# A change to a kernel

A Trainium2 kernel in Tile for eight cores. Each change is traced through the code before it is run; then its result is given, and at the end why.

## The inputs

From the reference program:

~~~python
kernel_name = 'mk_sandwich_d1_jaxref_r4_604cac'
~~~

The reference program's inputs, by name, type and shape, before any split over the cores:

~~~text
L0_attn_x: bfloat16 [8, 512, 256]
L0_attn_log_A_real: bfloat16 [256, 64]
L0_attn_A_imag: bfloat16 [256, 64]
L0_attn_C_re: bfloat16 [256, 64]
L0_attn_C_im: bfloat16 [256, 64]
L0_attn_log_dt: bfloat16 [256]
L0_attn_D: bfloat16 [256]
L0_attn_ln_w: bfloat16 [256]
L0_attn_ln_b: bfloat16 [256]
L0_ffn_ln_g: bfloat16 [256]
L0_ffn_ln_b: bfloat16 [256]
L0_ffn_rW: bfloat16 [256, 8]
L0_ffn_rb: bfloat16 [8]
L0_ffn_W1: bfloat16 [8, 256, 512]
L0_ffn_b1: bfloat16 [8, 512]
L0_ffn_W2: bfloat16 [8, 512, 256]
L0_ffn_b2: bfloat16 [8, 256]
~~~

## The kernel

This version passes the check below.

~~~python
import contextlib
import numpy as np
import ml_dtypes
from concourse import bass, mybir
F32 = mybir.dt.float32
BF16 = mybir.dt.bfloat16
ALU = mybir.AluOpType
ACT = mybir.ActivationFunctionType
GROUPS = [list(range(8))]
CORES = ("core_a", "core_b", "hbm")
EPS = 1e-5
TWO_PI = 2.0 * np.pi
MAGIC = float(1.5 * 2**23)
def input_shard_spec():
    h = (CORES, None)
    return {
        "L0_attn_x": (CORES, None, None),
        "L0_attn_log_A_real": h,
        "L0_attn_A_imag": h,
        "L0_attn_C_re": h,
        "L0_attn_C_im": h,
        "L0_attn_log_dt": (CORES,),
        "L0_attn_D": (CORES,),
    }
def _bf(a):
    return np.ascontiguousarray(a).astype(ml_dtypes.bfloat16)
def _fwd(pos):
    f = np.arange(128)[None, :].astype(np.float64)
    re = np.cos(TWO_PI * f * pos / 256)
    im = -np.sin(TWO_PI * f * pos / 256)
    im[:, 0] = np.cos(np.pi * pos[:, 0])
    return np.concatenate([re, im], axis=1)
def _c0():
    c = np.zeros((128, 84))
    c[:32, 0:32] = np.eye(32)
    c[:, 32:48] = 32.0 * np.arange(16)
    c[:, 48] = 1.0
    c[:, 49:81] = np.arange(32)
    return _bf(c)
def _cdft():
    m = np.arange(128)[:, None].astype(np.float64)
    f = m
    mt = m.T
    g1 = 2 * np.cos(TWO_PI * f * mt / 256) / 256
    g1[0] = 1.0 / 256
    g2 = -g1
    g2[0] = np.cos(np.pi * mt[0]) / 256
    g3 = -2 * np.sin(TWO_PI * f * mt / 256) / 256
    g3[0] = 0
    return _bf(np.concatenate([_fwd(m), g1, g2, g3, np.eye(128)], axis=1))
def _cph():
    b = np.arange(32)[:, None].astype(np.float64)
    c = np.zeros((64, 4, 256))
    for o in range(4):
        c[:32, o] = _fwd(128.0 + 32 * o + b)
        c[32:, o] = _fwd(32.0 * o + b)
    return _bf(c.reshape(64, 1024))
def kernel(tc, ins, outs):
    nc = tc.nc
    V, S, G, T = nc.vector, nc.scalar, nc.gpsimd, nc.tensor
    I = {k.replace("L0_attn_", "a_").replace("L0_ffn_", "f_"): v for k, v in ins.items()}
    out = outs[0]
    c0_d = nc.inline_tensor(_c0(), name="c0t")
    cd_d = nc.inline_tensor(_cdft(), name="cdft")
    cp_d = nc.inline_tensor(_cph(), name="cph")
    with (
        tc.sbuf_pool(name="sb", bufs=1) as sb,
        tc.sbuf_pool(name="wk", bufs=2) as wk,
        tc.psum_pool(name="psA", bufs=3) as psA,
        tc.psum_pool(name="psB", bufs=2) as psB,
        tc.psum_pool(name="psC", bufs=2) as psC,
        tc.psum_pool(name="psY", bufs=1) as psY,
    ):
        def pa(shape, dt=F32, name="pa"):
            return psA.tile(shape, dt, name=name, tag="A")
        def pb(shape, dt=F32, name="pb"):
            return psB.tile(shape, dt, name=name, tag="B")
        def py(shape, dt=F32, name="py"):
            return psY.tile(shape, dt, name=name, tag="Y")
        def pc(shape, dt=F32, name="pc"):
            return psC.tile(shape, dt, name=name, tag="C")
        def st(shape, dt=F32, name="t"):
            return sb.tile(shape, dt, name=name, tag=name)
        prm = [st([32, 64], BF16, f"prm{i}") for i in range(4)]
        c0 = st([128, 84], BF16, "c0")
        ldt = st([128, 16], BF16, "ldt")
        x = st([128, 4, 256], BF16, "x")
        dd = st([64, 32], BF16, "dd")
        cd = st([128, 768], BF16, "cd")
        cp = st([64, 4, 256], BF16, "cp")
        nc.gpsimd.dma_start(
            out=ldt[:], in_=I["a_log_dt"][:].rearrange("(g d) -> g d", g=2).unsqueeze(1).to_broadcast([2, 64, 16])
        )
        nc.sync.dma_start(out=prm[0][:], in_=I["a_log_A_real"][:, :])
        nc.scalar.dma_start(out=c0[:], in_=c0_d[:, :])
        nc.sync.dma_start(out=prm[1][:], in_=I["a_A_imag"][:, :])
        nc.sync.dma_start(out=prm[2][:], in_=I["a_C_re"][:, :])
        nc.sync.dma_start(out=prm[3][:], in_=I["a_C_im"][:, :])
        nc.gpsimd.dma_start(out=x[:], in_=I["a_x"][0].rearrange("(c p) h -> p c h", p=128))
        nc.sync.dma_start(out=cd[:], in_=cd_d[:, :])
        nc.sync.dma_start(out=cp[:], in_=cp_d[:, :].rearrange("p (o f) -> p o f", o=4))
        nc.sync.dma_start(out=dd[32:33, :], in_=I["a_D"][:].unsqueeze(0))
        lnw = st([128, 256], BF16, "lnw")
        lnb = st([128, 256], BF16, "lnb")
        nc.sync.dma_start(out=lnw[:], in_=I["a_ln_w"][:].partition_broadcast(128))
        nc.sync.dma_start(out=lnb[:], in_=I["a_ln_b"][:].partition_broadcast(128))
        bt = st([36, 128], BF16, "bt")
        nc.sync.dma_start(out=bt[0:32, :], in_=I["f_b1"][:, :].rearrange("e (j p) -> (e j) p", p=128))
        nc.sync.dma_start(out=bt[32:34, :], in_=I["f_ln_g"][:].rearrange("(k p) -> k p", p=128))
        nc.sync.dma_start(out=bt[34:36, :], in_=I["f_ln_b"][:].rearrange("(k p) -> k p", p=128))
        b2 = st([8, 256], BF16, "b2")
        nc.sync.dma_start(out=b2[:], in_=I["f_b2"][:, :])
        rw = st([128, 2, 8], BF16, "rw")
        nc.sync.dma_start(out=rw[:], in_=I["f_rW"][:, :].rearrange("(k p) e -> p k e", p=128))
        rb = st([128, 8], BF16, "rb")
        nc.sync.dma_start(out=rb[:], in_=I["f_rb"][:].partition_broadcast(128))
        w = st([128, 8, 2048], BF16, "w")
        w1 = w[:, :, 0:1024].rearrange("p e (k f) -> p e k f", k=2)
        w2 = w[:, :, 1024:2048].rearrange("p e (j h) -> p e j h", j=4)
        first = 3
        def weights(lo, hi):
            for e in range(lo, hi):
                nc.sync.dma_start(out=w1[:, e], in_=I["f_W1"][e].rearrange("(k p) f -> p k f", p=128))
                nc.sync.dma_start(out=w2[:, e], in_=I["f_W2"][e].rearrange("(j p) h -> p j h", p=128))
        weights(0, first)
        id32 = c0[0:32, 0:32]
        fa = cd[:, 0:256]
        g1, g2, g3, ident = (cd[:, 256 + 128 * i : 384 + 128 * i] for i in range(4))
        halfpi = st([128, 1], name="halfpi")
        V.memset(halfpi[:], TWO_PI / 4)
        mhalf = st([128, 4], name="mhalf")
        V.memset(mhalf[:], -0.5)
        dum = st([128, 4], name="dum")
        order = contextlib.ExitStack()
        ET = mybir.EngineType
        pool_order = contextlib.ExitStack()
        pool_order.enter_context(tc.manual_schedule(engines={ET.Pool}))
        order.enter_context(tc.manual_schedule(engines={ET.DVE, ET.Activation}))
        S.activation(dum[:, 0:1], halfpi[:], ACT.Exp)
        def warm(k, after=None):
            with tc.issue_after(after.ins) if after is not None else contextlib.nullcontext():
                p = pa([128, 256], name="warm")
                for _ in range(k):
                    mm = T.matmul(p[:], lhsT=cd[:, 0:128], rhs=cd[:, 0:256], start=True, stop=True)
            return mm
        last_inv = [None]
        def stats(src, name, n):
            mv = st([128, n, 2], name=name + "mv")
            for i in range(n):
                s6 = wk.tile([128, 6], F32, name=name + "s6", tag="s6", bufs=8)
                V.bn_stats(s6[:], src(i))
                V.bn_aggr(mv[:, i, :], s6[:])
            return mv
        last_pow = [None]
        def rsq(mv, name, n, scale=1.0, eps=EPS):
            r = st([128, n], name=name + "r")
            ve = st([128, n], name=name + "ve")
            V.tensor_scalar(ve[:], mv[:, :, 1], scale, eps, ALU.mult, ALU.add)
            last_pow[0] = G.tensor_tensor(r[:], ve[:], mhalf[:, 0:n], ALU.pow)
            return r
        pT = pc([128, 4, 16], name="pT")
        pT2 = pc([128, 4, 16], name="pT2")
        for i in range(4):
            for g in range(2):
                T.matmul(
                    (pT if i < 2 else pT2)[64 * g : 64 * g + 64, i, :],
                    lhsT=prm[i][:],
                    rhs=id32[:, 16 * g : 16 * g + 16],
                    start=True,
                    stop=True,
                )
        dt = st([128, 16], name="dt")
        S.activation(dt[:], ldt[:], ACT.Exp)
        ea = st([128, 16], name="ea")
        S.activation(ea[:], pT[:, 0, :], ACT.Exp)
        u = st([128, 16], name="u")
        V.scalar_tensor_tensor(u[:], pT[:, 1, :], 1.0 / TWO_PI, dt[:], ALU.mult, ALU.mult)
        dre = st([128, 16], name="dre")
        V.scalar_tensor_tensor(dre[:], ea[:], -1.0, dt[:], ALU.mult, ALU.mult)
        warm(34)
        lo, hi = slice(0, 17), slice(17, 49)
        def outer(eng, dst, src, part):
            n = part.stop - part.start
            eng.tensor_tensor(
                dst[:, :, part],
                src[:].unsqueeze(2).to_broadcast([128, 16, n]),
                c0[:, 32 + part.start : 32 + part.stop].unsqueeze(1).to_broadcast([128, 16, n]),
                ALU.mult,
            )
        t = st([128, 16, 49], name="tph")
        ra = st([128, 16, 49], name="ra")
        E = st([128, 16, 49], name="E")
        rr = st([128, 16, 49], name="rr")
        f = st([128, 16, 49], name="f")
        af = st([128, 16, 49], name="af")
        cs = st([128, 2, 16, 49], name="cs")
        outer(G, ra, dre, hi)
        outer(V, ra, dre, lo)
        c4 = st([128, 3, 16], name="c4")
        S.copy(c4[:, 0, :], pT[:, 1, :])
        S.copy(c4[:, 1:3, :], pT2[:, 2:4, :])
        aimc, cr, ci = (c4[:, i, :] for i in range(3))
        S.activation(E[:, :, lo], ra[:, :, lo], ACT.Exp)
        S.activation(E[:, :, hi], ra[:, :, hi], ACT.Exp)
        for part in (lo, hi):
            outer(V, t, u, part)
        for part in (lo, hi):
            V.tensor_scalar(rr[:, :, part], t[:, :, part], MAGIC, None, ALU.add)
        for part in (lo, hi):
            V.scalar_tensor_tensor(f[:, :, part], rr[:, :, part], MAGIC, t[:, :, part], ALU.subtract, ALU.subtract)
        a2 = st([128, 2, 16], name="a2")
        G.tensor_tensor(a2[:, 0, :], ea[:], ea[:], ALU.mult)
        G.tensor_tensor(a2[:, 1, :], aimc, aimc, ALU.mult)
        den = st([128, 16], name="den")
        G.tensor_tensor(den[:], a2[:, 0, :], a2[:, 1, :], ALU.add)
        inv = st([128, 16], name="inv")
        V.reciprocal(inv[:], den[:])
        q = st([128, 4, 16], name="q")
        G.tensor_tensor(q[:, 0, :], ci, aimc, ALU.mult)
        G.tensor_tensor(q[:, 1, :], cr, ea[:], ALU.mult)
        G.tensor_tensor(q[:, 2, :], ci, ea[:], ALU.mult)
        G.tensor_tensor(q[:, 3, :], cr, aimc, ALU.mult)
        qq = st([128, 2, 16], name="qq")
        G.tensor_tensor(qq[:, 0, :], q[:, 0, :], q[:, 1, :], ALU.subtract)
        G.tensor_tensor(qq[:, 1, :], q[:, 2, :], q[:, 3, :], ALU.add)
        qri = st([128, 2, 16], name="qri")
        G.tensor_tensor(qri[:], qq[:], inv[:].unsqueeze(1).to_broadcast([128, 2, 16]), ALU.mult)
        for part in (lo, hi):
            V.scalar_tensor_tensor(af[:, :, part], f[:, :, part], -1.0, f[:, :, part], ALU.mult, ALU.max)
        turn = -TWO_PI * (1 - 1e-6)
        for part in (lo, hi):
            S.activation(cs[:, 1, :, part], f[:, :, part], ACT.Sin, scale=turn)
            S.activation(cs[:, 0, :, part], af[:, :, part], ACT.Sin, bias=halfpi[:], scale=turn)
        S.activation(dum[:, 2:3], cs[:, 0, 0, 48:49], ACT.Gelu)
        mv1 = st([128, 4, 2], name="mv1")
        def xstats(cs_):
            for c in cs_:
                s6 = wk.tile([128, 6], F32, name="s6", tag="s6", bufs=8)
                V.bn_stats(s6[:], x[:, c, :])
                V.bn_aggr(mv1[:, c, :], s6[:])
        ecs = st([128, 2, 16, 17], name="ecs")
        R = st([128, 2, 16, 2, 32], BF16, "R")
        for c in (1, 0):
            V.tensor_tensor(ecs[:, c], cs[:, c, :, lo], E[:, :, lo], ALU.mult)
        G.tensor_tensor(R[:, 1, :, 0], cs[:, 1, :, hi], E[:, :, hi], ALU.mult)
        S.copy(R[:, 1, :, 1], R[:, 1, :, 0])
        G.tensor_tensor(R[:, 0, 0:10, 0], cs[:, 0, 0:10, hi], E[:, 0:10, hi], ALU.mult)
        nr = ecs[:, 0, :, 16:17].rearrange("p h o -> p o h").to_broadcast([128, 2, 16])
        ni = ecs[:, 1, :, 16:17].rearrange("p h o -> p o h").to_broadcast([128, 2, 16])
        al = st([128, 2, 2, 16], name="al")
        V.tensor_tensor(al[:, 1], ni, qri[:], ALU.mult)
        V.scalar_tensor_tensor(al[:, 0], nr, 1.0, qri[:], ALU.subtract, ALU.mult)
        V.tensor_scalar(al[:], al[:], 2.0, None, ALU.mult)
        ab = st([128, 2, 16], name="ab")
        V.tensor_tensor(ab[:, 0, :], al[:, 0, 0, :], al[:, 1, 1, :], ALU.add)
        V.tensor_tensor(ab[:, 1, :], al[:, 1, 0, :], al[:, 0, 1, :], ALU.subtract)
        V.tensor_tensor(R[:, 0, 10:16, 0], cs[:, 0, 10:16, hi], E[:, 10:16, hi], ALU.mult)
        S.copy(R[:, 0, :, 1], R[:, 0, :, 0])
        m1 = st([128, 2, 16, 16], name="m1")
        m2 = st([128, 2, 16, 16], name="m2")
        for i, m in enumerate((m1, m2)):
            V.tensor_tensor(
                m[:], ecs[:, :, :, 0:16], ab[:, i, :].unsqueeze(1).unsqueeze(3).to_broadcast([128, 2, 16, 16]), ALU.mult
            )
        L = st([128, 2, 16, 16], BF16, "L")
        V.tensor_tensor(L[:, 0], m1[:, 0], m2[:, 1], ALU.subtract)
        V.scalar_tensor_tensor(L[:, 1], m1[:, 1], -1.0, m2[:, 0], ALU.mult, ALU.subtract)
        dd1 = st([64, 32], BF16, "dd1")
        G.tensor_scalar(dd1[32:33, :], dd[32:33, :], 1.0, None, ALU.add)
        kb = st([64, 16, 32], BF16, "kb")
        G.memset(kb[0:32, 0:4, :], 0.0)
        x1 = st([128, 4, 256], BF16, "x1")
        def xnorm(cs_):
            for c in cs_:
                V.tensor_scalar(
                    x1[:, c, :], x[:, c, :], mv1[:, c, 0:1], r1[c // 2][:, c % 2 : c % 2 + 1], ALU.subtract, ALU.mult
                )
        pk = [pc([64, 16, 16], name=f"pk{g}") for g in range(2)]
        for h in range(16):
            for g in range(2):
                rows = slice(64 * g, 64 * g + 64)
                for c in range(2):
                    mm = T.matmul(
                        pk[g][:, h, :],
                        lhsT=R[rows, c, h].rearrange("p g b -> p (g b)"),
                        rhs=L[rows, c, h, :],
                        start=(c == 0),
                        stop=(c == 1),
                    )
                    last_inv[0] = mm
        warm(7, last_inv[0])
        r1 = {}
        def r1s(half):
            cs_ = slice(2 * half, 2 * half + 2)
            r1[half] = rsq(mv1[:, cs_], f"n1{half}", 2)
        xstats((0, 1))
        r1s(0)
        for g in range(2):
            hs = slice(16 * g, 16 * g + 16)
            V.tensor_copy(kb[0:32, 4:16, hs], pk[g][0:32, :, 0:12].rearrange("p h a -> p a h"))
            hs = slice(16 - 16 * g, 32 - 16 * g)
            S.copy(kb[32:64, :, hs], pk[1 - g][32:64].rearrange("p h a -> p a h"))
        pf = [pc([128, 128], name=f"pf{c}") for c in range(2)]
        for c in range(2):
            for o in range(4):
                T.matmul(
                    pf[c][:],
                    lhsT=cp[:, o, c * 128 : c * 128 + 128],
                    rhs=kb[:, o : o + 13 : 4, :],
                    start=(o == 0),
                    stop=False,
                    skip_group_check=True,
                )
            T.matmul(
                pf[c][:, 0:32],
                lhsT=cp[32:33, 0, c * 128 : c * 128 + 128],
                rhs=dd1[32:33, :],
                start=False,
                stop=True,
                skip_group_check=True,
            )
        xf = st([128, 3, 4, 256], BF16, "xf")
        def spectrum(half):
            hs = slice(2 * half, 2 * half + 2)
            for c in range(2):
                p = pc([128, 2, 256], name="pxf")
                last_inv[0] = T.matmul(p[:], lhsT=fa[:, c * 128 : c * 128 + 128], rhs=x1[:, hs, :], start=True, stop=True)
                S.copy(xf[:, c, hs, :], p[:])
            G.tensor_copy(xf[:, 2, hs, :], xf[:, 0, hs, :])
        ks = st([128, 2, 128], BF16, "ks")
        xnorm((0, 1))
        V.tensor_copy(ks[:, 0], pf[0][:])
        S.copy(ks[:, 1], pf[1][:])
        xstats((2, 3))
        vx = st([128, 4], name="vx")
        V.tensor_scalar(vx[:], mv1[:, :, 1], 1.0 + EPS, EPS * EPS, ALU.mult, ALU.add)
        kall = st([128, 8, 256], BF16, "kall")
        with tc.collective(replica_groups=GROUPS, shared_outs=[kall[:]], sems=1) as cc:
            (recv,) = cc.sems
            inc = cc.remote_dma_broadcast_einops(
                kall[:], ks[:].rearrange("p c n -> p (c n)"), remote_sem=recv, repeat="R p f -> S p R f"
            )
            cc.wait_inc(recv, inc, acquire=[kall[:]])
        spectrum(0)
        warm(12, last_inv[0])
        r1s(1)
        xnorm((2, 3))
        S.copy(w[0:1, first:8, 0:2048:1024], kall[0:1, 0 : 8 - first, 0:2])
        weights(first, 8)
        pbt = pa([128, 36], name="pbt")
        T.matmul(pbt[:], lhsT=bt[:], rhs=ident[0:36, 0:36], start=True, stop=True)
        cols = st([128, 36], name="cols")
        S.copy(cols[:], pbt[:])
        kv = kall[:].rearrange("p r (c d h) -> p c d r h", c=2, d=4)
        x2 = st([128, 4, 256], F32, "x2")
        acc = st([128, 4, 256], F32, "acc")
        inverse = ((g1, g2), (g3, g3))
        def conv(c0_, n, bank=py):
            ybox = []
            def yt():
                if not ybox:
                    ybox.append(bank([128, n, 256], name="y"))
                return ybox[0]
            last = c0_ + n - 1
            steps, psteps = [], []
            def products(d, w, c, pr, lo, k):
                (G if d >= 2 else V).tensor_tensor(
                    pr[:, c].rearrange("p n (r h) -> p n r h", r=8),
                    xf[:, w + c, lo : lo + k, :].rearrange("p n (r h) -> p n r h", r=8),
                    kv[:, c, d].unsqueeze(1).to_broadcast([128, k, 8, 32]),
                    ALU.mult,
                )
            def pair(d, w, pr, lo):
                (G if d >= 2 else V).tensor_tensor(
                    pr[:, :, 0].rearrange("p c (r h) -> p c r h", r=8),
                    xf[:, w : w + 2, lo, :].rearrange("p c (r h) -> p c r h", r=8),
                    kv[:, :, d],
                    ALU.mult,
                )
            def invert(d, w, c, pr, k):
                last_inv[0] = T.matmul(
                    yt()[:, n - k : n, :],
                    lhsT=inverse[w][c],
                    rhs=pr[:, c],
                    start=(d == 0 and w == 0 and c == 0),
                    stop=(d == last and w == 1 and c == 1),
                    skip_group_check=True,
                )
            def step(d, w, c, box):
                put = deferred.append if d >= 2 else lambda f: f()
                lo = max(c0_ - d, 0)
                k = last - d - lo + 1
                if c == 0:
                    box.append(wk.tile([128, 2, k, 256], BF16, name="pr", tag=f"pr{k}{d >= 2}", bufs=6))
                pr = box[0]
                if k == 1:
                    if c == 0:
                        pair(d, w, pr, lo)
                        for c_ in range(2):
                            put(lambda c_=c_: invert(d, w, c_, pr, k))
                else:
                    products(d, w, c, pr, lo, k)
                    put(lambda: invert(d, w, c, pr, k))
            for d in range(last + 1):
                k = last - d - max(c0_ - d, 0) + 1
                for w in range(2):
                    box = []
                    for c in range(2 if k > 1 else 1):
                        (psteps if d >= 2 else steps).append(lambda d=d, w=w, c=c, box=box: step(d, w, c, box))
            return yt, steps, psteps
        pending = []
        later, starts, weights_of = {}, {}, {}
        ppending, deferred = [], []
        def pfill(k):
            for _ in range(min(k, len(ppending))):
                ppending.pop(0)()
        def fill(k):
            for _ in range(min(k, len(pending))):
                pending.pop(0)()
        def chain(c0_, n, yt, nm, zT, z_lo=0):
            def moments(src, what):
                mv = st([128, n, 2], name=nm + what + "mv")
                s6 = [wk.tile([128, 6], F32, name=nm + "s6", tag="s6", bufs=8) for _ in range(n)]
                for i in range(n):
                    V.bn_stats(s6[i][:], src(i))
                yield
                for i in range(n):
                    V.bn_aggr(mv[:, i, :], s6[i][:])
                yield
                return mv
            y = yt()
            mv2 = yield from moments(lambda i: y[:, i, :], "n2")
            r2 = rsq(mv2, nm + "n2", n)
            yield
            tt = st([128, n, 256], F32, nm + "tt")
            for i in range(n):
                V.scalar_tensor_tensor(tt[:, i, :], y[:, i, :], mv2[:, i, 0:1], lnw[:], ALU.subtract, ALU.mult)
            yield
            for i in range(n):
                V.scalar_tensor_tensor(tt[:, i, :], tt[:, i, :], r2[:, i : i + 1], lnb[:], ALU.mult, ALU.add)
            yield
            mv3 = yield from moments(lambda i: tt[:, i, :], "n3")
            r3 = rsq(mv3, nm + "n3", n)
            v3 = st([128, n], name=nm + "v3")
            V.tensor_scalar(v3[:], mv3[:, :, 1], 1.0 + EPS, None, ALU.mult)
            yield
            cov = st([128, n], name=nm + "cov")
            c2 = st([128, n], name=nm + "c2")
            for i in range(n):
                junk = wk.tile([128, 256], BF16, name="junk", tag="junk", bufs=2)
                V.scalar_tensor_tensor(
                    junk[:],
                    x[:, c0_ + i, :],
                    mv1[:, c0_ + i, 0:1],
                    tt[:, i, :],
                    ALU.subtract,
                    ALU.mult,
                    accum_out=cov[:, i : i + 1],
                )
            yield
            V.tensor_scalar(c2[:], cov[:], 2.0 * (1.0 + EPS) / 256, None, ALU.mult)
            yield
            ve4 = st([128, n], name=nm + "ve4")
            for i in range(n):
                ri, k = r3[:, i : i + 1], slice(i, i + 1)
                V.scalar_tensor_tensor(v3[:, k], v3[:, k], ri, c2[:, k], ALU.mult, ALU.add)
            yield
            for i in range(n):
                ri, k = r3[:, i : i + 1], slice(i, i + 1)
                V.scalar_tensor_tensor(ve4[:, k], v3[:, k], ri, vx[:, c0_ + i : c0_ + i + 1], ALU.mult, ALU.add)
            r4b = st([128, n], name=nm + "r4b")
            G.tensor_tensor(r4b[:], ve4[:], mhalf[:, 0:n], ALU.pow)
            yield
            xs = st([128, n, 256], F32, nm + "xs")
            m4 = st([128, n], name=nm + "m4")
            for i in range(n):
                ri = r3[:, i : i + 1]
                V.scalar_tensor_tensor(xs[:, i, :], tt[:, i, :], ri, x[:, c0_ + i, :], ALU.mult, ALU.add)
            yield
            for i in range(n):
                ri = r3[:, i : i + 1]
                V.scalar_tensor_tensor(
                    m4[:, i : i + 1], mv3[:, i, 0:1], ri, mv1[:, c0_ + i, 0:1], ALU.mult, ALU.add
                )
            yield
            z0 = st([128, n, 256], BF16, nm + "z0")
            for i in range(n):
                V.tensor_scalar(z0[:, i, :], xs[:, i, :], m4[:, i : i + 1], r4b[:, i : i + 1], ALU.subtract, ALU.mult)
            for k in range(2):
                pz = pc([128, n * 128], BF16, name="pz")
                for i in range(n):
                    T.transpose(pz[:, i * 128 : i * 128 + 128], z0[:, i, k * 128 : k * 128 + 128], ident)
                S.activation(
                    zT[:, k, z_lo : z_lo + n * 128],
                    pz[:],
                    ACT.Identity,
                    bias=cols[:, 34 + k : 35 + k],
                    scale=cols[:, 32 + k : 33 + k],
                )
            yield
            v4 = st([128, n], name=nm + "v4")
            V.tensor_scalar(v4[:], ve4[:], 1.0 / (1.0 + EPS), EPS - EPS * EPS / (1.0 + EPS), ALU.mult, ALU.add)
            r4 = st([128, n], name=nm + "r4")
            G.tensor_tensor(r4[:], v4[:], mhalf[:, 0:n], ALU.pow)
            def start(eng=G):
                for i in range(n):
                    eng.tensor_scalar(
                        acc[:, c0_ + i, :], xs[:, i, :], m4[:, i : i + 1], r4[:, i : i + 1], ALU.subtract, ALU.mult
                    )
            def residual():
                c3 = st([128, n], name=nm + "c3")
                G.tensor_tensor(c3[:], mv3[:, :, 0], r3[:], ALU.mult)
                for i in range(n):
                    G.tensor_scalar(x2[:, c0_ + i, :], xs[:, i, :], c3[:, i : i + 1], None, ALU.subtract)
            later[nm] = residual
            starts[nm] = start
            yield
        def router(c0_, n, zT, z_lo, nm):
            pl = pc([128, n, 8], name="pl")
            for i in range(n):
                for k in range(2):
                    T.matmul(
                        pl[:, i, :],
                        lhsT=zT[:, k, z_lo + i * 128 : z_lo + i * 128 + 128],
                        rhs=rw[:, k, :],
                        start=(k == 0),
                        stop=(k == 1),
                    )
            sp = [128, n, 8]
            lg = st(sp, name=nm + "lg")
            V.tensor_tensor(lg[:], pl[:], rb[:].unsqueeze(1).to_broadcast(sp), ALU.add)
            yield
            mx = st(sp, name=nm + "mx")
            for i in range(n):
                V.max(mx[:, i, :], lg[:, i, :])
            yield
            sh = st(sp, name=nm + "sh")
            V.tensor_tensor(sh[:], lg[:], mx[:, :, 0:1].to_broadcast(sp), ALU.subtract)
            th = st(sp, name=nm + "th")
            S.activation(th[:], sh[:], ACT.Tanh, scale=0.5)
            yield
            om = st(sp, name=nm + "om")
            V.tensor_scalar(om[:], th[:], -1.0, 1.0, ALU.mult, ALU.add)
            yield
            V.reciprocal(om[:], om[:])
            yield
            ex = st(sp, name=nm + "ex")
            em = st(sp, name=nm + "em")
            Z = st([128, n], name=nm + "Z")
            s2 = st([128, n], name=nm + "s2")
            for i in range(n):
                V.scalar_tensor_tensor(ex[:, i], th[:, i], 1.0, om[:, i], ALU.add, ALU.mult, accum_out=Z[:, i : i + 1])
            yield
            for i in range(n):
                V.scalar_tensor_tensor(
                    em[:, i], lg[:, i], mx[:, i, 1:2], ex[:, i], ALU.is_ge, ALU.mult, accum_out=s2[:, i : i + 1]
                )
            yield
            dn = st([128, n], name=nm + "dn")
            V.scalar_tensor_tensor(dn[:], Z[:], 1e-8, s2[:], ALU.mult, ALU.max)
            yield
            V.reciprocal(dn[:], dn[:])
            yield
            wt = st(sp, name=nm + "wt")
            V.tensor_tensor(wt[:], em[:], dn[:].unsqueeze(2).to_broadcast(sp), ALU.mult)
            weights_of[nm] = wt
            yield
        def turned(n, wt, nm):
            wtb = st([128, n, 8], BF16, nm + "wtb")
            V.tensor_copy(wtb[:], wt[:])
            pw = pc([8, n * 128], BF16, name="pw")
            for i in range(n):
                T.transpose(pw[:, i * 128 : i * 128 + 128], wtb[:, i, :], ident)
            wT = st([8, n * 128], BF16, nm + "wT")
            V.tensor_copy(wT[:], pw[:])
            return wT
        def bias2(c0_, n, wT):
            for k in range(c0_, c0_ + n):
                if f"p{k}" in later:
                    later[f"p{k}"]()
            pq = pc([128, n, 256], name="pq")
            for i in range(n):
                T.matmul(pq[:, i, :], lhsT=wT[:, i * 128 : i * 128 + 128], rhs=b2[:], start=True, stop=True)
            hs = slice(c0_, c0_ + n)
            V.tensor_tensor(acc[:, hs, :], acc[:, hs, :], pq[:], ALU.add)
        wb = st([128, 8, 128], BF16, "wb")
        def spread(wT):
            for lo, hi in ((0, 4), (4, 8)):
                p = pc([128, hi - lo, 128], name="pwb")
                for e in range(lo, hi):
                    T.matmul(
                        p[:, e - lo, :], lhsT=id32[0:8, e : e + 1].to_broadcast([8, 128]), rhs=wT, start=True, stop=True
                    )
                V.tensor_copy(wb[:, lo:hi, :], p[:])
        def scale(e, hid, eng=G):
            h = wk.tile([128, 4, 128], BF16, name="hidw", tag="hidw", bufs=8)
            eng.tensor_tensor(h[:], hid[:, :, 128:256], wb[:, e, :].unsqueeze(1).to_broadcast([128, 4, 128]), ALU.mult)
            return h
        hi3 = st([128, 256], BF16, "hi3")
        def base():
            G.tensor_copy(hi3[:], acc[:, 3, :])
        last_hidden = [None]
        def hidden(e, zT, lo=0, hi=256, hid=None):
            if hid is None:
                hid = wk.tile([128, 4, 256], BF16, name="hid", tag="hid", bufs=8)
            for j in range(4):
                ph = pa([128, 256], name="ph")[:, 0 : hi - lo]
                for k in range(2):
                    last_hidden[0] = T.matmul(
                        ph, lhsT=w1[:, e, k, j * 128 : j * 128 + 128], rhs=zT[:, k, lo:hi], start=(k == 0), stop=(k == 1)
                    )
                S.activation(hid[:, j, lo:hi], ph, ACT.Gelu, bias=cols[:, e * 4 + j : e * 4 + j + 1])
            return hid
        def hidden1(e, zT, lo, hid=None):
            if hid is None:
                hid = wk.tile([128, 4, 256], BF16, name="hid", tag="hid", bufs=8)
            ph = pa([128, 4, 128], name="ph1")
            T.matmul(
                ph[:],
                lhsT=bt[0:32, :],
                rhs=id32[:, 4 * e : 4 * e + 4].unsqueeze(2).to_broadcast([32, 4, 128]),
                start=True,
                stop=False,
                skip_group_check=True,
            )
            for j in range(4):
                for k in range(2):
                    last_hidden[0] = T.matmul(
                        ph[:, j],
                        lhsT=w1[:, e, k, j * 128 : j * 128 + 128],
                        rhs=zT[:, k, lo : lo + 128],
                        start=False,
                        stop=(k == 1),
                        skip_group_check=True,
                    )
            S.activation(hid[:, :, lo : lo + 128], ph[:], ACT.Gelu)
            return hid
        def project(c0_, i, e, hid, wt, late=False, turns=None):
            bank = pa if late else pb
            if turns is not None:
                bank = (pb, pb, py)[turns[0] % 3]
                turns[0] += 1
            po = bank([128, 256], name="po")
            for j in range(4):
                mm = T.matmul(po[:], lhsT=hid[:, j, i * 128 : i * 128 + 128], rhs=w2[:, e, j, :], start=(j == 0), stop=(j == 3))
            we = wt[:, i, e : e + 1]
            a = acc[:, c0_ + i, :]
            V.scalar_tensor_tensor(a, po[:], we, a, ALU.mult, ALU.add)
            return mm
        ov = out[:, :, :].rearrange("b (c p) h -> p b c h", p=128)
        epst = st([128, 1], name="epst")
        V.memset(epst[:], EPS)
        every = [st([128, 8, n * 256], BF16, f"every{i}") for i, n in enumerate((2, 1, 1))]
        parts = ((slice(0, 128),), (slice(0, 64), slice(64, 128)), [slice(32 * k, 32 * k + 32) for k in range(4)])
        def finish(i, c0_, n):
            nm = f"c{c0_}"
            if i < 2:
                mv5 = stats(lambda k: acc[:, c0_ + k, :], nm + "n5", n)
            else:
                mv5 = st([128, 1, 2], name="mv5")
                s65 = st([128, 2, 6], name="s65")
                for h in range(2):
                    V.bn_stats(s65[:, h, :], last[h][:])
                V.bn_aggr(mv5[:, 0, :], s65[:].rearrange("p h s -> p (h s)"))
            if i == 2:
                sd = st([128, 1], name="sd")
                S.activation(sd[:], mv5[:, 0, 1:2], ACT.Sqrt, bias=epst[:])
                r5 = st([128, 1], name="r5")
            else:
                r5 = rsq(mv5, nm + "n5", n)
            for k in range(n):
                a = acc[:, c0_ + k, :]
                for src, half in ((a, slice(0, 256)),) if i < 2 else zip(last, spans):
                    V.tensor_scalar(acc[:, c0_ + k, half], src[:], mv5[:, k, 0:1], None, ALU.subtract)
            if i == 2:
                V.reciprocal(r5[:], sd[:])
            yield
            fin = st([128, n, 256], BF16, nm + "fin")
            for k in range(n):
                c = c0_ + k
                V.scalar_tensor_tensor(fin[:, k], acc[:, c, :], r5[:, k : k + 1], x2[:, c, :], ALU.mult, ALU.add)
            ev = every[i]
            first_sem = sum(len(p) for p in parts[:i])
            sems = cc.sems[first_sem : first_sem + len(parts[i])]
            incs = [
                cc.remote_dma_broadcast_einops(
                    ev[rows], fin[rows].rearrange("p c h -> p (c h)"), remote_sem=recv, repeat="R p f -> S p R f"
                )
                for rows, recv in zip(parts[i], sems)
            ]
            for rows, recv, inc, queue in zip(parts[i], sems, incs, (nc.sync, nc.scalar if i == 2 else nc.sync) * 2):
                cc.wait_inc(recv, inc, acquire=[ev[rows]])
                evv = ev[rows].rearrange("p b (c h) -> p b c h", c=n)
                for k in range(n):
                    queue.dma_start(out=ov[rows, :, c0_ + k], in_=evv[:, :, k])
            yield
        zA = st([128, 2, 256], BF16, "zA")
        zB = st([128, 2, 256], BF16, "zB")
        y, steps, _ = conv(0, 1)
        for f_ in steps:
            f_()
        spectrum(1)
        y1, steps1, _ = conv(1, 1, pb)
        y2, steps, ppending = conv(2, 2)
        chains = {"a": chain(0, 1, y, "p0", zA), "b": chain(1, 1, y1, "p1", zA, 128)}
        def interleave(turns):
            for turn in turns:
                if turn in chains:
                    next(chains[turn], None)
                elif turn == "c":
                    steps1.pop(0)()
                elif turn == "y":
                    steps.pop(0)()
                elif turn == "p":
                    ppending.pop(0)()
                elif turn == "r":
                    next(route)
                elif turn == "0":
                    starts["p0"](V)
                else:
                    warm(18, last_inv[0])
        route = router(0, 1, zA, 0, "r0")
        interleave("ccaaapacacwaaaababaabpaaabbbbrbbrbrbbbbapprrbryryr0yryrb")
        starts["p1"](V)
        interleave("p" * len(ppending))
        order.close()
        cc = order.enter_context(
            tc.collective(replica_groups=GROUPS, shared_outs=[ev[:] for ev in every], sems=7)
        )
        wt0 = weights_of["r0"]
        hids = [hidden(e, zA, 0, 128) for e in range(3)]
        for _ in router(1, 1, zA, 128, "r1"):
            pass
        wt1 = weights_of["r1"]
        early = 3
        for e in range(early):
            project(0, 0, e, hids[e], wt0)
        for e in range(early):
            hidden(e, zA, 128, 256, hids[e])
        interleave("y" * len(steps))
        def both(e):
            project(0, 0, e, hids[e], wt0, turns=three)
            project(1, 0, e, hids[e][:, :, 128:256], wt1, turns=three)
        three = [0]
        for e in range(early):
            project(1, 0, e, hids[e][:, :, 128:256], wt1)
        with tc.issue_after(last_hidden[0].ins):
            for f_ in deferred:
                f_()
        for _ in chain(2, 2, y2, "p2", zB):
            pass
        starts["p2"]()
        for e in range(early, 8):
            hids.append(hidden(e, zA))
            both(e)
        bias2(0, 1, turned(1, wt0, "r0"))
        bias2(1, 1, turned(1, wt1, "r1"))
        for _ in router(2, 2, zB, 0, "r2"):
            pass
        wt1 = weights_of["r2"]
        spans = (slice(0, 192), slice(192, 256))
        last = []
        def gather_experts(h, es):
            half = spans[h]
            if es is None:
                last.append((py, pc)[h]([128, half.stop - half.start], name=f"last{h}"))
                T.matmul(last[h][:], lhsT=ident, rhs=hi3[:, half], start=True, stop=False, skip_group_check=True)
                T.matmul(last[h][:], lhsT=w3, rhs=b2[:, half], start=False, stop=False, skip_group_check=True)
                return
            for e in range(*es):
                for j in range(4):
                    T.matmul(
                        last[h][:],
                        lhsT=scaled[e][:, j, :],
                        rhs=w2[:, e, j, half],
                        start=False,
                        stop=(e == 7 and j == 3),
                        skip_group_check=True,
                    )
        with tc.manual_schedule(engines={ET.DVE}):
            wT = turned(2, wt1, "r2")
            w3 = wT[:, 128:256]
            fin0 = finish(0, 0, 2)
            next(fin0)
            hids = [hidden(0, zB)]
            project(2, 0, 0, hids[0], wt1, turns=three)
            spread(w3)
            base()
            next(fin0)
            scaled = {}
            on_dve = (1, 3, 6, 7)
            for e in range(1, 8):
                split = e >= 6
                if e - 1 not in on_dve:
                    scaled[e - 1] = scale(e - 1, hids[e - 1])
                hids.append(hidden(e, zB, 0, 128) if split else hidden(e, zB))
                project(2, 0, e, hids[e], wt1, turns=three if e < 5 else None)
                if e in on_dve and not split:
                    scaled[e] = scale(e, hids[e], V)
                if e == 4:
                    bias2(2, 1, wT)
            fin2 = finish(1, 2, 1)
            next(fin2)
            for h in range(2):
                gather_experts(h, None)
                gather_experts(h, (0, 6))
            for e in range(6, 8):
                hidden(e, zB, 128, 256, hids[e])
            scaled[6] = scale(6, hids[6], V)
            next(fin2)
            scaled[7] = scale(7, hids[7], V)
            for h in range(2):
                gather_experts(h, (6, 8))
            S.activation(dum[:, 3:4], hids[7][:, 3, 255:256], ACT.Sqrt, scale=0.0, bias=epst[:])
            for _ in finish(2, 3, 1):
                pass
        order.close()
        pool_order.close()
~~~

## The check

Each version is built for the chip and then run in the instruction-level simulator with its race detector on. The run must end, and the outputs must be finite and agree with the reference within bounds. A version can fail by a data race, a semaphore race, a deadlock, NaN or inf, wrong values, a read of memory that it has not written, or a refusal by the build. The simulator fills memory that was never written with NaN and refuses most reads of bytes that still belong to an earlier tile. Tile gives a tile its slot at its first write; tiles of one tag take their slots in the order in which the code first writes them, while other ready work may be reordered; a deadlock over slots is found when the kernel is built. The race detector takes semaphore waits and drains, with what follows from them, as order. Queue order serves between TensorE's matmuls and transposes, except in the row-tile case below; on another engine it does not order a compute instruction's write after an earlier compute instruction's read, whatever the distance. It also counts as data races, when nothing orders them, two engines on one PSUM bank and 32-partition quadrant, reads included; two matmuls from different row tiles of one tiling mode into one bank and quadrant; and two Pool instructions in which different Q7 cores both read or both write the same 16 partitions, the cores being counted from each operand's start partition. A wait on an engine's compute instruction covers its earlier compute instructions. Most reads of SBUF or PSUM bytes last written under another tensor's name are refused, padding included.

## Change 1, to the kernel above

~~~diff
--- before.py
+++ after.py
@@ -571,27 +571,28 @@
             pw = pc([8, n * 128], BF16, name="pw")
             for i in range(n):
                 T.transpose(pw[:, i * 128 : i * 128 + 128], wtb[:, i, :], ident)
+                yield
             wT = st([8, n * 128], BF16, nm + "wT")
             V.tensor_copy(wT[:], pw[:])
-            return wT
-        def bias2(c0_, n, wT):
-            for k in range(c0_, c0_ + n):
-                if f"p{k}" in later:
-                    later[f"p{k}"]()
+            turned_of[nm] = wT
+        turned_of = {}
+        def bias2(c0_, n, nm):
+            wT = turned_of[nm]
             pq = pc([128, n, 256], name="pq")
             for i in range(n):
                 T.matmul(pq[:, i, :], lhsT=wT[:, i * 128 : i * 128 + 128], rhs=b2[:], start=True, stop=True)
+                yield
             hs = slice(c0_, c0_ + n)
             V.tensor_tensor(acc[:, hs, :], acc[:, hs, :], pq[:], ALU.add)
         wb = st([128, 8, 128], BF16, "wb")
-        def spread(wT):
-            for lo, hi in ((0, 4), (4, 8)):
-                p = pc([128, hi - lo, 128], name="pwb")
-                for e in range(lo, hi):
-                    T.matmul(
-                        p[:, e - lo, :], lhsT=id32[0:8, e : e + 1].to_broadcast([8, 128]), rhs=wT, start=True, stop=True
-                    )
-                V.tensor_copy(wb[:, lo:hi, :], p[:])
+        def spread(lo, hi):
+            w3 = turned_of["r2"][:, 128:256]
+            p = pc([128, hi - lo, 128], name="pwb")
+            for e in range(lo, hi):
+                T.matmul(p[:, e - lo, :], lhsT=id32[0:8, e : e + 1].to_broadcast([8, 128]), rhs=w3, start=True, stop=True)
+                if e % 2:
+                    yield
+            V.tensor_copy(wb[:, lo:hi, :], p[:])
         def scale(e, hid, eng=G):
             h = wk.tile([128, 4, 128], BF16, name="hidw", tag="hidw", bufs=8)
             eng.tensor_tensor(h[:], hid[:, :, 128:256], wb[:, e, :].unsqueeze(1).to_broadcast([128, 4, 128]), ALU.mult)
@@ -753,64 +754,91 @@
         for e in range(early, 8):
             hids.append(hidden(e, zA))
             both(e)
-        bias2(0, 1, turned(1, wt0, "r0"))
-        bias2(1, 1, turned(1, wt1, "r1"))
+        for k, wt in ((0, wt0), (1, wt1)):
+            if f"p{k}" in later:
+                later[f"p{k}"]()
+            for _ in turned(1, wt, f"r{k}"):
+                pass
+            for _ in bias2(k, 1, f"r{k}"):
+                pass
         for _ in router(2, 2, zB, 0, "r2"):
             pass
         wt1 = weights_of["r2"]
         spans = (slice(0, 192), slice(192, 256))
         last = []
-        def gather_experts(h, es):
-            half = spans[h]
-            if es is None:
-                last.append((py, pc)[h]([128, half.stop - half.start], name=f"last{h}"))
-                T.matmul(last[h][:], lhsT=ident, rhs=hi3[:, half], start=True, stop=False, skip_group_check=True)
-                T.matmul(last[h][:], lhsT=w3, rhs=b2[:, half], start=False, stop=False, skip_group_check=True)
-                return
-            for e in range(*es):
-                for j in range(4):
+        def part(e):
+            for j in range(4 if e is not None else 2):
+                for h, half in enumerate(spans):
+                    if e is None and j == 0:
+                        last.append(pc([128, half.stop - half.start], name=f"last{h}"))
+                    if e is None:
+                        lhs, rhs = (ident, hi3[:, half]) if j == 0 else (turned_of["r2"][:, 128:256], b2[:, half])
+                    else:
+                        lhs, rhs = scaled[e][:, j, :], w2[:, e, j, half]
                     T.matmul(
-                        last[h][:],
-                        lhsT=scaled[e][:, j, :],
-                        rhs=w2[:, e, j, half],
-                        start=False,
-                        stop=(e == 7 and j == 3),
-                        skip_group_check=True,
+                        last[h][:], lhsT=lhs, rhs=rhs, start=(e is None and j == 0), stop=(e == 7 and j == 3), skip_group_check=True
                     )
-        with tc.manual_schedule(engines={ET.DVE}):
-            wT = turned(2, wt1, "r2")
-            w3 = wT[:, 128:256]
-            fin0 = finish(0, 0, 2)
-            next(fin0)
-            hids = [hidden(0, zB)]
-            project(2, 0, 0, hids[0], wt1, turns=three)
-            spread(w3)
-            base()
-            next(fin0)
-            scaled = {}
+                yield
+        def projected(e):
+            po = (pb, pb, py)[three[0] % 3]([128, 256], name="po")
+            three[0] += 1
+            for j in range(4):
+                T.matmul(po[:], lhsT=hids[e][:, j, 0:128], rhs=w2[:, e, j, :], start=(j == 0), stop=(j == 3))
+                yield
+            a = acc[:, 2, :]
+            V.scalar_tensor_tensor(a, po[:], wt1[:, 0, e : e + 1], a, ALU.mult, ALU.add)
+        def now(f):
+            f()
+            return
+            yield
+        def scaling(e):
+            def f():
+                scaled[e] = scale(e, hids[e], V if e in on_dve else G)
+            return f
+        with tc.manual_schedule(engines={ET.DVE, ET.PE}):
+            hids, scaled = [], {}
             on_dve = (1, 3, 6, 7)
-            for e in range(1, 8):
-                split = e >= 6
-                if e - 1 not in on_dve:
-                    scaled[e - 1] = scale(e - 1, hids[e - 1])
-                hids.append(hidden(e, zB, 0, 128) if split else hidden(e, zB))
-                project(2, 0, e, hids[e], wt1, turns=three if e < 5 else None)
-                if e in on_dve and not split:
-                    scaled[e] = scale(e, hids[e], V)
-                if e == 4:
-                    bias2(2, 1, wT)
-            fin2 = finish(1, 2, 1)
-            next(fin2)
-            for h in range(2):
-                gather_experts(h, None)
-                gather_experts(h, (0, 6))
-            for e in range(6, 8):
-                hidden(e, zB, 128, 256, hids[e])
-            scaled[6] = scale(6, hids[6], V)
-            next(fin2)
-            scaled[7] = scale(7, hids[7], V)
-            for h in range(2):
-                gather_experts(h, (6, 8))
+            fin0, fin2 = finish(0, 0, 2), finish(1, 2, 1)
+            calls = {"A": fin0, "B": fin0, "C": fin2, "D": fin2}
+            def work(plan):
+                for c, k in zip(plan[0::2], plan[1::2]):
+                    if c == "p":
+                        yield from projected(int(k))
+                    elif c == "s":
+                        yield from part(int(k))
+                    elif c == "h":
+                        yield from part(None)
+                    elif c == "m":
+                        yield from now(scaling(int(k)))
+                    elif c == "t":
+                        yield from turned(2, wt1, "r2")
+                    elif c == "w":
+                        yield from spread(4 * int(k), 4 * int(k) + 4)
+                    elif c == "b":
+                        yield from bias2(2, 1, "r2")
+                    elif c == "r":
+                        yield from now(later["p2"])
+                    elif c == "i":
+                        yield from now(base)
+                    else:
+                        yield from now(lambda: next(calls[c]))
+            todo = work("A0t0p0w0w1B0r0i0b0p1m0m1h0p2m2s0p3m3p4m4s1p5m5p6s2p7C0s3s4s5m6D0m7s6s7")
+            def block(e, j, lo, hi):
+                ph = pa([128, 256], name="ph")[:, 0 : hi - lo]
+                for k in range(2):
+                    T.matmul(ph, lhsT=w1[:, e, k, j * 128 : j * 128 + 128], rhs=zB[:, k, lo:hi], start=(k == 0), stop=(k == 1))
+                S.activation(hids[e][:, j, lo:hi], ph, ACT.Gelu, bias=cols[:, e * 4 + j : e * 4 + j + 1])
+            quota = "0000221222122212221222121111111111111112"
+            spots = [(e, j, 0, 256) for e in range(6) for j in range(4)]
+            spots += [(e, j, lo, lo + 128) for lo in (0, 128) for e in (6, 7) for j in range(4)]
+            for (e, j, lo, hi), count in zip(spots, quota):
+                if j == 0 and lo == 0:
+                    hids.append(wk.tile([128, 4, 256], BF16, name="hid", tag="hid", bufs=8))
+                block(e, j, lo, hi)
+                for _ in range(int(count)):
+                    next(todo, None)
+            for _ in todo:
+                pass
             S.activation(dum[:, 3:4], hids[7][:, 3, 255:256], ACT.Sqrt, scale=0.0, bias=epst[:])
             for _ in finish(2, 3, 1):
                 pass
~~~

### Trace

1. Hunks in the diff's order.
   - `turned` becomes a generator. It yields after each transpose, then writes `wT` and stores it in `turned_of[nm]`. Tag C.
   - `bias2` takes a name, no longer calls `later`, and yields after each matmul. Tag C, `acc`.
   - `spread(lo, hi)` handles half of `wb` per call and yields on odd `e`. Tag C.
   - The calls for chunks 0 and 1 now run `later` first, then `turned`, then `bias2`.
   - `gather_experts` becomes `part(e)`. Both `last` tiles are now in tag C, where `last[0]` was in Y.
   - `projected` rotates B, B, Y for all eight experts.
   - The tail is driven by a plan string, with `quota` spacing it between `block` calls; `manual_schedule` now covers DVE and PE.

2. First two hunks, Python names. `turned_of = {}` stands after `def turned` but before any call, so the closure finds it. `part` was the loop variable of `for part in (lo, hi)`; the only earlier function using that name, `outer`, has it as a parameter. `for k, wt in ((0, wt0), (1, wt1))` builds its tuple before `wt1 = weights_of["r2"]`, so chunk 1 still gets r1. `projected` and `work` read `wt1` after the rebinding and get r2, as the old tail did. `lo`, `hi`, `e` and `j` are rebound by the `spots` loop, but the helper functions bind their own.

3. Does anything run lazily that should run at once? `turned(1, ...)` and `bias2(k, 1, ...)` are exhausted by `for _ in`, so their copies and adds are emitted. `later["p0"]` and `later["p1"]` move ahead of the transposes; they touch `c3` and `x2` on Pool from `mv3`, `r3`, `xs`, all written in the chains. `finish(0, 0, 2)` reads `x2` only in its second part, B. Closed by that order.

4. Yield counts. `now` has `return` before its `yield`, so A, B, C, D, r, i and m take no unit and run with the next one. t has 2 units (n=2), p 4, each w 2 (e=1,3 or 5,7), b 1, h 2, s 4. Code after a subgenerator's last yield runs on the following `next`.
   Units: t 1-2, p0 3-6, w0 7-8, w1 9-10, b 11, p1 12-15, h 16-17, p2 18-21, s0 22-25, p3 26-29, p4 30-33, s1 34-37, p5 38-41, p6 42-45, s2 46-49, p7 50-53, s3 54-57, s4 58-61, s5 62-65, s6 66-69, s7 70-73.

5. Quota. The string splits as 0000, five times 2212, then 1111 1111 1111 1112: 40 digits. `spots` has 24 + 16 = 40 entries, so `zip` drops no block.
   Cumulative units at the end of e0: 0; e1: 2, 4, 5, 7; e2: 9, 11, 12, 14; e3: 16, 18, 19, 21; e4: 23, 25, 26, 28; e5: 30, 32, 33, 35; e6 low: 36-39; e7 low: 40-43; e6 high: 44-47; e7 high: 48, 49, 50, 52.

6. Does any projection read a `hid` before its blocks are emitted? p0 starts at unit 3, in e1 j=1, after e0. p1 starts at 12, in e2 j=2, after e1. p2 starts at 18, in e3 j=1. p3 starts at 26, in e4 j=2. p4 starts at 30, after e5 j=0. p5 starts at 38, in e6 j=2. p6 starts at 42, in e7 low j=2, after all four e6 low blocks. p7 starts at 50, in e7 high j=2, after all e7 low blocks. Each reads only columns 0:128. Closed.

7. Does any scaling read columns 128:256 too early? m0 and m1 run on unit 16 (e0 and e1 whole). m2 runs on 22, m3 on 30, m4 on 34, m5 on 42; experts 2 to 5 are computed 256 wide and each is done by then (e5 ends before 36). m6 and m7 run on 66, after the `spots` loop stopped at 52. `wb` is needed whole: w0's copy is emitted on unit 9, w1's on unit 11, both before 16. Each s follows its m: s0 at 22 after m0, s1 at 34 after m1, s2 at 46 after m2, s3 to s5 at 54 onward after m3 to m5, s6 and s7 after m6 and m7. Closed.

8. `hi3` and `turned_of["r2"]`. `turned`'s tail runs on unit 3, setting the entry; `spread` reads it from unit 7. `i0` emits `base` on unit 11, and h reads `hi3` at 16. `acc[:, 3, :]` was written by `starts["p2"]()` on Pool earlier. `bias2(2, 1, "r2")` uses `wT[:, 0:128]`, chunk 2; h and w use 128:256, chunk 3. These are the right halves.

9. Tag C has two slots. Could the two `last` tiles starve another C tile? Before unit 16 the C tiles are `pw`, two `pwb`, `pq`; their reading copies are emitted on units 3, 9, 11, 12. After h0 the plan holds only p, m, s, C and D. p uses B and Y, blocks use A, and `finish` allocates no PSUM. Both `last` tiles can hold C to the end.

10. Tags B, Y, A and the SBUF rings. `projected` emits its reader, the DVE `scalar_tensor_tensor`, on the `next` after its fourth matmul, before the next projection's first write, since `todo` is one serial generator. So B and Y release in order; `last[0]` no longer sits in Y, which makes the rotation for experts 5 to 7 free. Each A tile's GELU follows its two matmuls. `hid` has 8 slots and the tail makes 8 tiles, all replacing zA tiles whose projections were emitted earlier. `hidw` has 8 slots for 8 scalings.

11. Can fixed PE order form a cycle with DVE and Pool order? All three follow emission order, and steps 6 to 10 show that every producer and slot release is emitted before its consumer. The earliest unfinished instruction therefore always has its predecessors done. ACT is not fixed here, and its activations wait only on earlier matmuls. No cycle.

12. Accumulation. `part(None)` sets `start` only at j=0, once per bank; the two halves occupy separate tiles, hence separate banks. The Trainium skill's PSUM page says a `first_mm` clears bits over its own 2 KiB bank, so interleaving h=0 and h=1 does not disturb either group. PE issue order is fixed, and PE matmuls complete in program order per the TensorE page. `stop` falls at e=7, j=3 for both. The K=8 matmul between K=128 ones has operands at partition 0, so it lies in the first rows, not a separate row tile of one mode. `wb` matmuls write disjoint columns with their own start and never accumulate.

13. `finish` order. A runs with unit 1, after both `bias2` calls. Its second part B comes before r, and fills `fin` from `x2[:, 0:2]`. p7's add into `acc[:, 2]` is emitted on unit 54, just before C, which reads it; b's add came on 12. r has already written `x2[:, 2:4]` when D reads chunk 2. The broadcasts remain in order 0, 1, 2 with the same `cc.sems` slices. The `for _ in todo` loop runs the last tail, so `last` is complete before `finish(2, 3, 1)` reads it.

14. Operand legality. `scale` on Pool (experts 0, 2, 4, 5) reads only SBUF; PSUM reads stay on DVE and ACT. `last[0]` takes 768 bytes per partition, `last[1]` 256, each within one bank. No SBUF tile is added.

15. Weighing. The riskiest new access is both `last` tiles holding tag C from unit 16; the plan's `b0` before `h0`, with its reader on unit 12, closes it. Next comes p7 against the split e7 blocks, closed by unit 50 falling after cumulative 43. No fault was found; what remains is unprinted builder behaviour for fixed PE order. The forecast is a pass.

Verdict before the run: it passes the check (chance of passing: 88 in 100).

### Result

The version passed the check.

## Why change 1 passed

A near version deadlocked:

~~~text
concourse.bass_interp.DeadlockException: Deadlock detected!
Tile pq_1297 (needed by I-1298, InstMatmult from kernel.py::583) is waiting for a slot of tag 'C' of pool 'psC' (bufs=2); all of that tag's slots are held by last0_1219, last1_1221.
If the tiles on a line above must be live at the same time, raise bufs= for their tag or give some of them another tag.
Core 0, ins I-1300, InstMatmult from kernel.py::829 deadlocked waiting for instruction I-1298, InstMatmult from kernel.py::583 to start in instruction I-1300
Core 0, ins I-1301, InstMatmult from kernel.py::829 deadlocked waiting for instruction I-1300, InstMatmult from kernel.py::829 to start in instruction I-1301
[cut]
~~~

From that version to this one:

~~~diff
--- before.py
+++ after.py
@@ -823,5 +823,5 @@
                     else:
                         yield from now(lambda: next(calls[c]))
-            todo = work("A0t0p0w0w1B0r0i0p1m0m1h0p2m2s0p3m3p4b0m4s1p5m5p6s2p7C0s3s4s5m6D0m7s6s7")
+            todo = work("A0t0p0w0w1B0r0i0b0p1m0m1h0p2m2s0p3m3p4m4s1p5m5p6s2p7C0s3s4s5m6D0m7s6s7")
             def block(e, j, lo, hi):
                 ph = pa([128, 256], name="ph")[:, 0 : hi - lo]
~~~

Tag C of `psC` has two slots, and change 1 puts both accumulators there: `last.append(pc([128, half.stop - half.start], name=f"last{h}"))` runs for h=0 and h=1 in `part(None)`, the plan's `h0`. They are released only after their last readers in `finish(2, 3, 1)`, which need the matmuls of `s7`. So every other C tile of the tail must be written and read out before `h0`. The plan does this: `t0`, `w0`, `w1` and `b0` all precede it, and the DVE add that empties `pq` is emitted before the two `last` tiles are first written. After `h0` the projections use B and Y and the blocks use A.

The near version has `b0` after `p4`, behind `h0`. Its message says `pq_1297` waits for a slot of tag C while all are held by `last0_1219, last1_1221`. PE order is fixed by `manual_schedule`, so the printed waiters I-1300 and I-1301 queue behind I-1298, and the later expert matmuls that would finish `last` stand behind it too. That a tile takes its slot at first write comes from the stated check; that it keeps the slot through its last reader is not stated there, but agrees with the message, which names the two `last` tiles as the holders. Moving `b0` is the whole difference.

On a chip. No chip run of this version is shown, and a pass in the simulator leaves that open.

The trace in hindsight. The forecast was right. Step 9 decided it: it lists `pw`, two `pwb` and `pq` as read out before the two `last` tiles take tag C, and step 15 names `b0` before `h0`, exactly the token the near version moved. Recounting the units gives 73 in all and 52 emitted by the `spots` loop, as the trace has. One clause is false: step 11 says that the ACT activations "wait only on earlier matmuls", but `S.activation(sd[:], mv5[:, 0, 1:2], ACT.Sqrt, bias=epst[:])` in `finish(2, 3, 1)` waits for `V.bn_aggr` on DVE; that instruction is emitted earlier too, so the conclusion of the step stands. Step 11 also rested in part on a guess about how fixed orders on several engines combine; the pass settles that this plan has no cycle. The same result settles the remaining doubt of step 15 about fixed PE order, for this plan only.

To carry over. When long-lived accumulators take every slot of a PSUM tag and the matmul order is fixed by hand, check that each other tile of that tag is either first written and read out earlier in that order, or first written only after the accumulators' last readers.
